# VectorE schedule of the warm-up step: the order of the trig-weight residuals, row maxima, value bias adds and layer-norm normalise

A Trainium2 kernel in raw Bass, reviewed for correctness before it was run.

## The reference

~~~python
import numpy as np
import jax
import jax.numpy as jnp
def _softmax(x, axis=-1):
    return jax.nn.softmax(x, axis=axis)
def _gelu(x):
    return jax.nn.gelu(x, approximate=True)
def _silu(x):
    return jax.nn.silu(x)
def _sigmoid(x):
    return jax.nn.sigmoid(x)
def _layernorm(x, axis=-1, eps=1e-05):
    m = jnp.mean(x, axis=axis, keepdims=True)
    v = jnp.var(x, axis=axis, keepdims=True)
    return (x - m) / jnp.sqrt(v + eps)
def _scatter_add(tgt, idx, src, axis=0):
    return tgt.at[idx].add(src)
def _segment_sum(src, seg, n):
    return jax.ops.segment_sum(src, seg, n)
kernel_name = 'mk_xattn_ffn_d1_seqx_r2_882e9a'
def setup_inputs(seed: int=0):
    np.random.seed(seed)
    _w = jnp.asarray
    def _rec_inputs():
        import jax
        import jax.numpy as jnp
        _rk = jax.random.key(seed)
        x = -0.0002928 + 1 * jax.random.normal(jax.random.fold_in(_rk, 1), (4, 2048, 512), jnp.float32)
        _lenS = 2048 - jax.random.randint(jax.random.fold_in(_rk, 7), (4,), 0, max(1, 2048 // 4) + 1, jnp.int32)
        _lenS2 = 128 - jax.random.randint(jax.random.fold_in(_rk, 8), (4,), 0, max(1, 128 // 4) + 1, jnp.int32)
        _ctx_768P = jax.random.normal(jax.random.fold_in(_rk, 11), (4, 16, 384), jnp.float32)
        _ctx_768c = jax.random.dirichlet(jax.random.fold_in(_rk, 511), 0.3 * jnp.ones((16,), jnp.float32), (4, 128))
        _ctx_768t = jnp.einsum('bsk,bkd->bsd', _ctx_768c, _ctx_768P)
        _ctx_768t = _ctx_768t * jax.lax.rsqrt(jnp.mean(jnp.square(_ctx_768t)) + 1e-12) * 0.953939
        ctx_768 = 2.09791e-05 + 1.00001 * (_ctx_768t + 0.3 * jax.random.normal(jax.random.fold_in(_rk, 611), (4, 128, 384), jnp.float32))
        return (x, ctx_768)
    x, ctx_768 = _rec_inputs()
    def _L0_xattn_setup():
        import jax, jax.numpy as jnp
        import numpy as np
        N_HEADS = 16
        DIMS = 512
        D_CTX = 384
        HEAD = DIMS // N_HEADS
        key = jax.random.key(seed)
        ks = jax.random.split(key, 10)
        s_q = 1.0 / np.sqrt(DIMS)
        s_c = 1.0 / np.sqrt(D_CTX)
        return {'x': jax.random.normal(ks[0], (2, 1024, DIMS), jnp.float32), 'context': jax.random.normal(ks[1], (2, 1024, D_CTX), jnp.float32), 'w_q': jax.random.normal(ks[2], (DIMS, DIMS), jnp.float32) * s_q, 'b_q': jax.random.normal(ks[3], (DIMS,), jnp.float32) * 0.01, 'w_k': jax.random.normal(ks[4], (D_CTX, DIMS), jnp.float32) * s_c, 'b_k': jax.random.normal(ks[5], (DIMS,), jnp.float32) * 0.01, 'w_v': jax.random.normal(ks[6], (D_CTX, DIMS), jnp.float32) * s_c, 'b_v': jax.random.normal(ks[7], (DIMS,), jnp.float32) * 0.01, 'w_o': jax.random.normal(ks[8], (DIMS, DIMS), jnp.float32) * s_q, 'b_o': jax.random.normal(ks[9], (DIMS,), jnp.float32) * 0.01}
    _L0_xattn_all = _L0_xattn_setup()
    _L0_xattn_in = {k: v for k, v in _L0_xattn_all.items() if k in ('w_q', 'b_q', 'w_k', 'b_k', 'w_v', 'b_v', 'w_o', 'b_o')}
    del _L0_xattn_all
    def _L0_ffn_setup():
        import jax, jax.numpy as jnp
        import numpy as np
        INPUT_SIZE = 512
        OUTPUT_SIZE = 512
        key = jax.random.key(seed)
        kx, kt, kp, ktn, kpn = jax.random.split(key, 5)
        x = jax.random.normal(kx, (8, 1024, INPUT_SIZE), dtype=jnp.float32)
        theta = jax.random.normal(kt, (INPUT_SIZE, OUTPUT_SIZE), dtype=jnp.float32) * 0.02
        phi = jax.random.normal(kp, (INPUT_SIZE, OUTPUT_SIZE), dtype=jnp.float32) * 0.02
        theta_noise = jax.random.normal(ktn, (INPUT_SIZE, OUTPUT_SIZE), dtype=jnp.float32) * 0.01
        phi_noise = jax.random.normal(kpn, (INPUT_SIZE, OUTPUT_SIZE), dtype=jnp.float32) * 0.01
        return {'x': x, 'theta': theta, 'phi': phi, 'theta_noise': theta_noise, 'phi_noise': phi_noise}
    _L0_ffn_all = _L0_ffn_setup()
    _L0_ffn_in = {k: v for k, v in _L0_ffn_all.items() if k in ('theta', 'phi', 'theta_noise', 'phi_noise')}
    del _L0_ffn_all
    return {'x': x, 'ctx_768': ctx_768, 'L0_xattn_w_q': _L0_xattn_in['w_q'], 'L0_xattn_b_q': _L0_xattn_in['b_q'], 'L0_xattn_w_k': _L0_xattn_in['w_k'], 'L0_xattn_b_k': _L0_xattn_in['b_k'], 'L0_xattn_w_v': _L0_xattn_in['w_v'], 'L0_xattn_b_v': _L0_xattn_in['b_v'], 'L0_xattn_w_o': _L0_xattn_in['w_o'], 'L0_xattn_b_o': _L0_xattn_in['b_o'], 'L0_ffn_theta': _L0_ffn_in['theta'], 'L0_ffn_phi': _L0_ffn_in['phi'], 'L0_ffn_theta_noise': _L0_ffn_in['theta_noise'], 'L0_ffn_phi_noise': _L0_ffn_in['phi_noise']}
def reference(x, ctx_768, L0_xattn_w_q, L0_xattn_b_q, L0_xattn_w_k, L0_xattn_b_k, L0_xattn_w_v, L0_xattn_b_v, L0_xattn_w_o, L0_xattn_b_o, L0_ffn_theta, L0_ffn_phi, L0_ffn_theta_noise, L0_ffn_phi_noise):
    import jax
    import jax.numpy as jnp
    def _L0_xattn_ref(x, context, w_q, b_q, w_k, b_k, w_v, b_v, w_o, b_o):
        import jax, jax.numpy as jnp
        import numpy as np
        N_HEADS = 16
        DIMS = 512
        D_CTX = 384
        HEAD = DIMS // N_HEADS
        B, Lq, D = x.shape
        q = x @ w_q + b_q
        k = context @ w_k + b_k
        v = context @ w_v + b_v
        q = q.reshape(B, Lq, N_HEADS, HEAD)
        k = k.reshape(B, -1, N_HEADS, HEAD)
        v = v.reshape(B, -1, N_HEADS, HEAD)
        scale = 1.0 / np.sqrt(HEAD).astype(np.float32)
        scores = jnp.einsum('bqhd,bkhd->bhqk', q, k) * scale
        weights = jax.nn.softmax(scores, axis=-1)
        out = jnp.einsum('bhqk,bkhd->bqhd', weights, v).reshape(B, Lq, D)
        return out @ w_o + b_o
    def _L0_ffn_ref(x, theta, phi, theta_noise, phi_noise):
        import jax, jax.numpy as jnp
        import numpy as np
        INPUT_SIZE = 512
        OUTPUT_SIZE = 512
        real = jnp.einsum('bti,io->bto', x, jnp.cos(theta + theta_noise))
        imag = jnp.einsum('bti,io->bto', x, jnp.sin(phi + phi_noise))
        return jnp.sqrt(real * real + imag * imag)
    x = x + _L0_xattn_ref(_layernorm(x, axis=-1), ctx_768, L0_xattn_w_q, L0_xattn_b_q, L0_xattn_w_k, L0_xattn_b_k, L0_xattn_w_v, L0_xattn_b_v, L0_xattn_w_o, L0_xattn_b_o)
    x = x + _L0_ffn_ref(_layernorm(x, axis=-1), L0_ffn_theta, L0_ffn_phi, L0_ffn_theta_noise, L0_ffn_phi_noise)
    return x
_drawn_inputs = setup_inputs
def setup_inputs(seed=0):
    import zlib
    import numpy as np
    out = dict(_drawn_inputs(seed))
    spreads = {}
    factors = {'L0_xattn_b_q': 36.444,
     'L0_xattn_b_k': 64.0,
     'L0_xattn_b_v': 6.792,
     'L0_xattn_b_o': 6.531,
     'L0_ffn_theta': 8.0,
     'L0_ffn_theta_noise': 8.0}
    for name, (base, spread) in spreads.items():
        noise = np.random.default_rng([zlib.crc32(name.encode()), seed]).standard_normal(out[name].shape)
        drawn = base * np.exp(spread * noise) if base else spread * noise
        out[name] = jnp.asarray(drawn.astype(out[name].dtype))
    for name, factor in factors.items():
        out[name] = (out[name] * factor).astype(out[name].dtype)
    return out
~~~

## The kernel before

This version passed the check below.

Parts that the change does not touch are left out, as marked.

~~~python
from contextlib import ExitStack
import concourse.bass as bass
from concourse import mybir
ALU = mybir.AluOpType
ACT = mybir.ActivationFunctionType
AX = mybir.AxisListType
F32 = mybir.dt.float32
F32R = mybir.dt.float32r
P = 128
NB = 4
LQ = 2048
LK = 128
D = 512
DC = 384
NH = 16
HD = D // NH
T = 256
SUB = T // P
NT = NB * LQ // T
FT = D // P
CT = DC // P
HG = P // HD
NG = NH // HG
PAIRS = NH // 2
SCALE = float(HD) ** -0.5
LN_EPS = 1e-5
KROWS = 3 * HD + 1
MAXROW = 3 * HD
PI = 3.14159265358979
TWO_PI_HI = 6.28125
TWO_PI_MID = 0.0019350051879882812
TWO_PI_LO = 2 * PI - TWO_PI_HI - TWO_PI_MID
TWO_PI_PARTS = (TWO_PI_HI, TWO_PI_MID, TWO_PI_LO)
ROUND = 1.5 * 2.0 ** 23
SIN_MAX = 3.1415925
CONSTS = 5
STACK_CONSTS = 2
Q_BANK, WO_BANK, FFN_BANK, MAXT_BANK, TR1_BANK, TR2_BANK = (0, 1), (2, 3), (0, 1, 3, 2), 2, (0, 1), (0, 3)
V_BANK = (2, 3, 2, 3)
EXP_LN_SET = "natural_log_exp_and_others"
ANGLE_TILES = 2 * FT
DVE_ANGLES, DVE_ANGLE_STEPS = (0, 1, 2, 3, 5), 6
POOL_ANGLES, POOL_ANGLE_STEPS = (4, 6, 7), 10
ANGLE_BUFFER = (0, 1, 2, 0, 1, 0, 1, 3)
FIRST = -2
LOOP_FIRST = 2
LOOP_TURNS = 7
LAST = NT + 1
# ... lines 49 to 76 left out
def steps(eng, step):
    for c in range(FIRST, LOOP_FIRST):
        step(Tile(0, c))
    with eng.Fori(0, LOOP_TURNS) as turn:
# ... lines 81 to 84 left out
def xattn_ffn(nc, x, ctx_768, w_q, b_q, w_k, b_k, w_v, b_v, w_o, b_o, theta, phi, theta_noise, phi_noise, out):
    with ExitStack() as stack:
        def sb(name, shape, dt=F32):
            return stack.enter_context(nc.sbuf_tensor(name, shape, dt))
        def ps(name, shape):
            return stack.enter_context(nc.psum_tensor(name, shape, F32))
        def sem(name):
            return stack.enter_context(nc.semaphore(name))
# ... lines 93 to 297 left out
        def _(pool):
# ... lines 299 to 331 left out
            def step(s):
# ... lines 333 to 340 left out
                if done.exists and not is_step(done, NT - 1):
                    wait(pool, root_ready, done, SUB, SUB)
                    for w in range(SUB):
                        pool.tensor_tensor(xres[:, done.batch, w], xres[:, done.batch, w], sq_real[:, w],
                                           ALU.add).then_inc(result_ready, 1)
                if is_step(s, FIRST):
                    add_noise(0)
                if new.exists:
                    inverse_deviation(new, 0, stats1_ready, vareps1_ready, rstd1_ready, xn1_ready)
                if is_step(s, FIRST + 1):
                    add_noise(5)
                if s.exists:
                    inverse_deviation(s, 1, stats2_ready, vareps2_ready, rstd2_ready, xn2_ready)
                if new.exists:
                    if is_step(s, FIRST):
                        add_noise(1)
                        pool.wait_ge(rows_loaded, 32)
# ... lines 358 to 360 left out
                    last.then_inc(xb_ready, 1)
                if is_step(s, FIRST):
                    add_noise(2)
                    add_noise(3)
                    add_noise(4)
                    reduce_angle(4, v_sb[:, NB - 1])
                if is_step(s, FIRST + 1):
                    pool.wait_ge(v_mm, NB)
                    for c in (6, 7):
# ... lines 370 to 373 left out
        def _(act):
# ... lines 375 to 403 left out
            def step(s):
# ... lines 405 to 463 left out
                    act.activation(sq_real, sq_real, ACT.Sqrt).then_inc(root_ready, SUB)
                    if q_tile.exists:
                        act.preload_act_table_set(EXP_LN_SET)
                if q_tile.exists:
                    wait(act, qstack_loaded, s, 16 * 3 * HG, 16 * 3 * HG)
                    wait(act, smax_mm, s, SUB * NG, SUB * NG)
                    for k in range(2):
                        wait(act, q_mm, q_tile, 2, k + 1)
                        for i in range(2):
                            g = 2 * k + i
                            last = act.activation(qt[:, 0, g], gen[:, Q_BANK[k], T * i:T * (i + 1)], ACT.Identity,
                                                  bias=bq_col[:, g:g + 1])
                        last.then_inc(q_hi, 1)
                if is_step(s, FIRST + 1):
                    weights_hi(wo, 2)
                    trig(3)
                    trig(4)
                if is_step(s, 0):
                    trig(5)
                    trig(6)
                    trig(7)
                    act.preload_act_table_set(EXP_LN_SET)
                if t1.exists and not loaded_early(t1):
                    load_x()
                if is_step(s, 1):
                    act.wait_ge(trig_lo, ANGLE_TILES)
                if ffn.exists:
                    square(0)
                if q_tile.exists:
                    wait(act, maxt_mm, q_tile, 1, 1)
                    wait(act, negmax_loaded, s, 16, 16)
                    act.activation(negmax[:], gen[0:NH, MAXT_BANK, 0:T], ACT.Copy, scale=-1.0).then_inc(negmax_ready, 1)
                if ffn.exists:
                    square(1)
                if is_step(s, FIRST):
                    transposed_hi(t1, xt1, TR1_BANK, tr1_mm, xt1_hi)
                    trig(2)
                    act.wait_ge(stack_filled, STACK_CONSTS)
                    act.wait_ge(khi_stacked, 16 * HG)
                if t1.exists:
                    wait(act, smax_mm, q_tile, SUB * NG, SUB * NG)
                    for j in range(HG):
                        last = act.activation(kmask[HD * j:HD * (j + 1), :, j, :],
                                              kstack[0:HD, j, :, t1.batch, :].bitcast(F32), ACT.Copy)
                    last.then_inc(kmask_ready, 1)
                if ffn.exists:
                    square(2)
                if t1.exists and not is_step(s, FIRST):
                    wait(act, q_mm, q_tile, 2, 2)
                    transposed_hi(t1, xt1, TR1_BANK, tr1_mm, xt1_hi)
                if q_tile.exists and starts_early(q_tile):
                    exps(q_tile, 0)
                    exps(q_tile, 1)
                if is_step(ffn, NT - 1):
                    last_roots(0)
                if ffn.exists:
                    square(3)
                if is_step(ffn, NT - 1):
                    last_roots(1)
                if s.exists:
                    wait(act, ffn_mm, ffn, 2 * SUB, 2 * SUB)
                    transposed_hi(s, xt2, TR2_BANK, tr2_mm, xt2_hi, (0,))
                if is_step(s, FIRST + 1):
                    act.preload_act_table_set(EXP_LN_SET)
            steps(act, step)
        @block.vector
        def _(dve):
            def reduce_angle(c):
                y, k = angle_in[c][:, 0], angle_in[c][:, 1]
                offset = angle_offset(c)
                n = DVE_ANGLE_STEPS * DVE_ANGLES.index(c)
                dve.wait_ge(angle_added, c + 1)
                dve.tensor_scalar(k, y, 1.0 / (2 * PI), offset / (2 * PI), ALU.mult, ALU.add).then_inc(dve_angle_step, 1)
                dve.wait_ge(dve_angle_step, n + 1)
                dve.tensor_scalar(k, k, ROUND, ROUND, ALU.add, ALU.subtract).then_inc(dve_angle_step, 1)
                for m, part in enumerate(TWO_PI_PARTS):
                    dve.wait_ge(dve_angle_step, n + 2 + m)
                    dve.scalar_tensor_tensor(y, k, -part, y, ALU.mult, ALU.add).then_inc(dve_angle_step, 1)
                dve.wait_ge(dve_angle_step, n + 5)
                dve.tensor_scalar(y, y, -SIN_MAX - offset, SIN_MAX - offset, ALU.max, ALU.min).then_inc(dve_angle_step, 1)
            def weights_lo(w, n):
                dve.wait_ge(whi_ready, n)
                dve.tensor_tensor(w[:, 1], w_in, w[:, 0].bitcast(F32), ALU.subtract).then_inc(wlo_ready, 1)
            def trig_rest(c):
                _, _, w, f = angle_source(c)
                dve.wait_ge(trig_hi, c + 1)
                dve.tensor_tensor(w[:, 1, f], angle_in[c][:, 0], w[:, 0, f].bitcast(F32),
                                  ALU.subtract).then_inc(trig_lo, 1)
            def values_in(b):
                dve.wait_ge(v_mm, b + 1)
                dve.tensor_tensor(v_sb[:, b], gen[:, V_BANK[b], :], bv_row, ALU.add).then_inc(v_ready, 1)
            def k_lo(g):
                dve.wait_ge(kthi_ready, g + 1)
                dve.scalar_tensor_tensor(kt_lo[:, g].rearrange("p b k -> p (b k)"), gen[:, g, :], bk_col[:, g:g + 1],
                                         kt_hi[:, g].rearrange("p b k -> p (b k)").bitcast(F32),
                                         ALU.add, ALU.subtract).then_inc(ktlo_ready, 1)
            def step(s):
                q_tile, t1, ffn = s + 1, s + 2, s + -1
                def normalise(tile, part, transposed, rstd_ready, ready):
                    wait(dve, rstd_ready, tile, 1, 1)
                    wait(dve, transposed, tile, 2, 0)
                    for w in range(SUB):
                        r = SUB * part + w
                        last = dve.tensor_scalar(xn[:, part, w], xres[:, tile.batch, w], meanvar[:, r, 0:1],
                                                 rstd[:, r:r + 1], ALU.subtract, ALU.mult)
                    last.then_inc(ready, 1)
                def row_stats(tile, part, w, ready, done):
                    wait(dve, ready, tile, SUB, w + 1)
                    dve.bn_stats(stats[:, SUB * part + w], xres[:, tile.batch, w]).then_inc(done, 1)
                def aggregate(tile, part, done, ready):
                    wait(dve, done, tile, SUB, SUB)
                    dve.sem_inc(passed, 1)
                    for w in range(SUB):
                        last = dve.bn_aggr(meanvar[:, SUB * part + w], stats[:, SUB * part + w])
                    last.then_inc(ready, 1)
                def x_stats():
                    dve.wait_ge(x_loaded[t1.batch], 16 * (t1.chunk + 1))
                    for w in range(SUB):
                        dve.bn_stats(stats[:, w], xres[:, t1.batch, w]).then_inc(bn_done, 1)
                    aggregate(t1, 0, bn_done, stats1_ready)
                def residual(w):
                    wait(dve, wo_mm, s, SUB, w + 1)
                    dve.tensor_tensor(xres[:, s.batch, w], gen[:, WO_BANK[w], :], xres[:, s.batch, w],
                                      ALU.add).then_inc(x2_ready, 1)
                def maxima(some):
                    for i in some:
                        w, g = i // NG, i % NG
                        wait(dve, smax_mm, q_tile, SUB * NG, i + 1)
                        dve.tensor_reduce(rowmax[:, w].rearrange("p (j g) -> p g j", g=NG)[:, g],
                                          smax_bank(i).rearrange("p (j k) -> p j k", j=HG),
                                          AX.X, ALU.max).then_inc(max_ready, 1)
                def add_squares(w):
                    wait(dve, sq_done, ffn, 2 * SUB, 2 * w + 2)
                    dve.tensor_tensor(sq_real[:, w], sq_real[:, w], sq_imag, ALU.add).then_inc(sum_ready, 1)
                def last_result(w):
                    wait(dve, root_ready, ffn, SUB, w + 1)
                    dve.tensor_tensor(xres[:, ffn.batch, w], xres[:, ffn.batch, w], sq_real[:, w],
                                      ALU.add).then_inc(result_ready, 1)
                def transposed_lo(tile, xt, banks, hi_done, ready, parts=(0, 1)):
                    for k in parts:
                        wait(dve, hi_done, tile, 2, k + 1)
                        dve.tensor_tensor(xt[:, 1, 2 * k:2 * k + 2].rearrange("p f t -> p (f t)"), gen[:, banks[k], :],
                                          xt[:, 0, 2 * k:2 * k + 2].rearrange("p f t -> p (f t)").bitcast(F32),
                                          ALU.subtract).then_inc(ready, 1)
                if s.exists:
                    wait(dve, wo_mm, s, SUB, 0)
                    def att_hi_part(g):
                        wait(dve, att_done, s, NG, g + 1)
                        dve.tensor_copy(att_t[:, 0, g], att[:, g % 2]).then_inc(att_hi, 1)
                    def att_lo_part(g):
                        wait(dve, att_hi, s, NG, g + 1)
                        dve.tensor_tensor(att_t[:, 1, g], att[:, g % 2], att_t[:, 0, g].bitcast(F32),
                                          ALU.subtract).then_inc(att_ready, 1)
                    for g in range(NG):
                        r, a = rden[:, g % 2], att[:, g % 2]
                        wait(dve, rden_ready, s, NG, g + 1)
                        wait(dve, att_ready, s, NG, g - 1)
                        dve.tensor_tensor(a, values_sums[:, g % 2, 1], r, ALU.mult).then_inc(newton_a, 1)
                        if g > 0:
                            att_hi_part(g - 1)
                        wait(dve, newton_a, s, NG, g + 1)
                        dve.scalar_tensor_tensor(r, a, 2.0, r, ALU.subtract, ALU.mult).then_inc(newton_b, 1)
                        if g > 0:
                            att_lo_part(g - 1)
                        wait(dve, newton_b, s, NG, g + 1)
                        dve.scalar_tensor_tensor(a, values_sums[:, g % 2, 0], -1.0, r, ALU.mult, ALU.mult).then_inc(att_done, 1)
                        if g == 1 and ffn.exists:
                            transposed_lo(ffn, xt2, TR2_BANK, xt2_hi, xt2_ready, (1,))
                    att_hi_part(NG - 1)
                    att_lo_part(NG - 1)
                elif ffn.exists:
                    transposed_lo(ffn, xt2, TR2_BANK, xt2_hi, xt2_ready, (1,))
                if is_step(s, FIRST + 1):
                    dve.wait_ge(rows_loaded, 32)
                    values_in(0)
                if q_tile.exists:
                    for k in range(2):
                        wait(dve, q_hi, q_tile, 2, k + 1)
                        for i in range(2):
                            g = 2 * k + i
                            last = dve.scalar_tensor_tensor(qt[:, 1, g], gen[:, Q_BANK[k], T * i:T * (i + 1)],
                                                            bq_col[:, g:g + 1], qt[:, 0, g].bitcast(F32),
                                                            ALU.add, ALU.subtract)
                        last.then_inc(q_ready, 1)
                if loaded_early(t1) and not is_step(t1, 0):
                    x_stats()
                if s.exists:
                    wait(dve, xb_ready, s, 1, 1)
                    residual(0)
                    row_stats(s, 1, 0, x2_ready, bn2_done)
                if q_tile.exists:
                    wait(dve, maxt_mm, s, 1, 1)
                    if is_step(s, FIRST + 1):
                        values_in(1)
                    maxima(range(2))
                if s.exists:
                    residual(1)
                if q_tile.exists:
                    maxima(range(2, 4))
                    if is_step(s, FIRST + 1):
                        trig_rest(3)
                        values_in(2)
                if s.exists:
                    row_stats(s, 1, 1, x2_ready, bn2_done)
                if q_tile.exists:
                    maxima(range(4, SUB * NG))
                    if is_step(s, FIRST + 1):
                        trig_rest(4)
                        values_in(3)
                if t1.exists and (is_step(t1, 0) or not loaded_early(t1)):
                    x_stats()
                if is_step(s, 0):
                    trig_rest(5)
                    trig_rest(6)
                    trig_rest(7)
                if is_step(s, FIRST):
                    reduce_angle(0)
                    dve.wait_ge(bias_loaded, 32)
                if t1.exists:
                    normalise(t1, 0, tr1_mm, rstd1_ready, xn1_ready)
                if s.exists:
                    aggregate(s, 1, bn2_done, stats2_ready)
                if ffn.exists:
                    add_squares(0)
                if is_step(s, FIRST):
                    k_lo(0)
                    trig_rest(0)
                    k_lo(1)
                    reduce_angle(1)
                    weights_lo(wq, 1)
                    k_lo(2)
                    trig_rest(1)
                    k_lo(3)
                if is_step(s, FIRST + 1):
                    weights_lo(wo, 2)
                if t1.exists:
                    transposed_lo(t1, xt1, TR1_BANK, xt1_hi, xt1_ready)
                if s.exists:
                    normalise(s, 1, tr2_mm, rstd2_ready, xn2_ready)
                if is_step(ffn, NT - 1):
                    last_result(0)
                if ffn.exists:
                    add_squares(1)
                if is_step(ffn, NT - 1):
                    last_result(1)
                if s.exists:
                    transposed_lo(s, xt2, TR2_BANK, xt2_hi, xt2_ready, (0,))
                if is_step(s, FIRST):
                    reduce_angle(2)
                    trig_rest(2)
                    reduce_angle(3)
                if is_step(s, FIRST + 1):
                    reduce_angle(5)
            steps(dve, step)
        @block.tensor
        def _(pe):
            def product3(out_, left, right, k_tiles=range(FT)):
                for f in k_tiles:
                    for n, (a, b) in enumerate(((0, 0), (0, 1), (1, 0))):
                        last = pe.matmul(out_, left(a, f), right(b, f), start=(f == 0 and n == 0),
                                         stop=(f == FT - 1 and n == 2))
                return last
            pe.wait_ge(consts_made, CONSTS)
            pe.wait_ge(ctx_loaded, 16)
            for c in range(CT):
                for b in range(NB):
                    last = pe.transpose(gen[:, c, LK * b:LK * (b + 1)], ctx_in[:, b, P * c:P * (c + 1)], ident[:])
                last.then_inc(ctxt_mm, 1)
            pe.wait_ge(ctxt_ready, CT)
            pe.wait_ge(wk_loaded, 16)
            for g in range(NG):
                for c in range(CT):
                    last = pe.matmul(gen[:, g, :], wk_in[:, c, P * g:P * (g + 1)], ctx_t[c],
                                     start=(c == 0), stop=(c == CT - 1))
                last.then_inc(kt_mm, 1)
            def v_product(b):
                if b == 0:
                    pe.wait_ge(wv_loaded, 16 * CT)
                    pe.wait_ge(ktlo_ready, NG)
                if b >= 2:
                    pe.wait_ge(v_ready, b - 1)
                for c in range(CT):
                    last = pe.matmul(gen[:, V_BANK[b], :], ctx_t[c][:, LK * b:LK * (b + 1)], wv_in[c],
                                     start=(c == 0), stop=(c == CT - 1))
                last.then_inc(v_mm, 1)
            def step(s):
                q_tile, t1, ffn = s + 1, s + 2, s + -1
                def pair_scores(tile, k):
                    g, j0 = k // 2, 2 * (k % 2)
                    if k == 0:
                        wait(pe, qstack_loaded, tile, 16 * 3 * HG, 16 * 3 * HG)
                        wait(pe, negmax_loaded, tile, 16, 16)
                    wait(pe, exp_done, tile, PAIRS, k - 1)
                    for i in range(2):
                        last = pe.matmul(scores[:, k % 2, i], kstack[0:KROWS, j0 + i, g, tile.batch],
                                         qstack[0:KROWS, j0 + i, g], start=True, stop=True)
                    last.then_inc(st_mm, 1)
                def values(g):
                    wait(pe, exp_done, s, PAIRS, 2 * g + 2)
                    wait(pe, att_done, s, NG, g - 1)
                    for part in range(2):
                        for j in range(HG):
                            h = HG * g + j
                            last = pe.matmul(values_sums[HD * j:HD * (j + 1), g % 2, part],
                                             ones[:] if part else v_sb[:, s.batch, HD * h:HD * (h + 1)],
                                             probs[:, (2 * g + j // 2) % 4, j % 2], start=True, stop=True,
                                             tile_position=(0, HD * j))
                    last.then_inc(pv_mm, 1)
                def q_group(g):
                    if not q_tile.exists:
                        return
                    if g == 0:
                        if is_step(q_tile, 0):
                            pe.wait_ge(wlo_ready, 1)
                        wait(pe, xt1_ready, q_tile, 2, 2)
                        wait(pe, xt2_ready, ffn, 2, 1)
                    last = product3(gen[:, Q_BANK[g // 2], T * (g % 2):T * (g % 2 + 1)],
                                    lambda a, f: wq[:, a, f, P * g:P * (g + 1)],
                                    lambda b, f: xt1[:, b, f])
                    if g % 2:
                        last.then_inc(q_mm, 1)
                if is_step(s, 0):
                    pe.wait_ge(kstack_loaded, 16 * 2 * HG)
                    pe.wait_ge(v_ready, NB)
                if s.exists:
                    if not starts_early(s):
                        pair_scores(s, 0)
                        pair_scores(s, 1)
                    for g in range(NG):
                        if g == 2:
                            q_group(0)
                        if g + 1 < NG:
                            pair_scores(s, 2 * g + 2)
                            pair_scores(s, 2 * g + 3)
                        values(g)
                else:
                    if is_step(s, FIRST + 1):
                        v_product(0)
                    q_group(0)
                for g in range(1, NG):
                    q_group(g)
                if is_step(s, FIRST + 1):
                    v_product(1)
                def scores_for_max(some):
                    for i in some:
                        w, g = i // NG, i % NG
                        if i >= 4:
                            wait(pe, max_ready, q_tile, SUB * NG, i - 3)
                        pe.matmul(smax_bank(i), qt[:, 0, g, P * w:P * (w + 1)],
                                  kmask[:, g].rearrange("p j k -> p (j k)"), start=True, stop=True).then_inc(smax_mm, 1)
                def feed_forward(u, k_tiles=range(FT)):
                    w, weights = u // 2, wsin if u % 2 else wcos
                    if is_step(ffn, 0) and u < 2:
                        pe.wait_ge(trig_lo, FT * (u + 1))
                    last = product3(gen[:, FFN_BANK[u], :], lambda a, f: xt2[:, a, f, P * w:P * (w + 1)],
                                    lambda b, f: weights[:, b, f], k_tiles)
                    if FT - 1 in k_tiles:
                        last.then_inc(ffn_mm, 1)
                def transposes(part, banks, done):
                    for k in range(2):
                        for f in (2 * k, 2 * k + 1):
                            for w in range(SUB):
                                at = T * (f % 2) + P * w
                                last = pe.transpose(gen[:, banks[k], at:at + P], xn[:, part, w, P * f:P * (f + 1)], ident[:])
                        last.then_inc(done, 1)
                def output_projection(w):
                    product3(gen[:, WO_BANK[w], :], lambda a, f: att_t[:, a, f, P * w:P * (w + 1)],
                             lambda b, f: wo[:, b, f]).then_inc(wo_mm, 1)
                if ffn.exists and not q_tile.exists:
                    wait(pe, xt2_ready, ffn, 2, 2)
                    wait(pe, sq_done, s + -2, 2 * SUB, 2 * SUB)
                    feed_forward(0)
                    feed_forward(1)
                if s.exists:
                    if is_step(s, 0):
                        pe.wait_ge(wlo_ready, 2)
                    wait(pe, att_ready, s, NG, NG)
                    wait(pe, sq_done, s + -2, 2 * SUB, 2 * SUB)
                    wait(pe, xt2_ready, ffn, 2, 2)
                    output_projection(0)
                if q_tile.exists:
                    wait(pe, kmask_ready, q_tile, 1, 1)
                    wait(pe, q_hi, q_tile, 2, 2)
                    wait(pe, att_done, s, NG, NG)
                    wait(pe, exp_done, s, PAIRS, PAIRS)
                    scores_for_max(range(4))
                if s.exists:
                    output_projection(1)
                if is_step(s, FIRST + 1):
                    v_product(2)
                if q_tile.exists:
                    scores_for_max(range(4, 6))
                    wait(pe, q_ready, q_tile, 2, 2)
                if ffn.exists and q_tile.exists:
                    wait(pe, xt2_ready, ffn, 2, 2)
                    feed_forward(0)
                if q_tile.exists:
                    scores_for_max(range(6, SUB * NG))
                if is_step(s, FIRST + 1):
                    v_product(3)
                    pe.wait_ge(v_ready, 3)
                if ffn.exists and q_tile.exists:
                    feed_forward(1, range(FT - 1))
                if q_tile.exists:
                    wait(pe, max_ready, q_tile, SUB * NG, SUB * NG)
                    wait(pe, x2_ready, s, SUB, 1)
                    for w in range(SUB):
                        last = pe.transpose(gen[0:NH, MAXT_BANK, P * w:P * (w + 1)], rowmax[:, w], ident[:])
                    last.then_inc(maxt_mm, 1)
                if ffn.exists and q_tile.exists:
                    feed_forward(1, range(FT - 1, FT))
                if ffn.exists:
                    wait(pe, x2_ready, s, SUB, SUB)
                    feed_forward(2)
                if is_step(s, FIRST):
                    pe.wait_ge(ktlo_ready, 2)
                if t1.exists:
                    wait(pe, xn1_ready, t1, 1, 1)
                    wait(pe, sq_done, ffn, 2 * SUB, 2)
                    transposes(0, TR1_BANK, tr1_mm)
                if q_tile.exists and starts_early(q_tile):
# ... lines 885 to 897 left out
_INS = ["x", "ctx_768", "L0_xattn_w_q", "L0_xattn_b_q", "L0_xattn_w_k", "L0_xattn_b_k", "L0_xattn_w_v",
        "L0_xattn_b_v", "L0_xattn_w_o", "L0_xattn_b_o", "L0_ffn_theta", "L0_ffn_phi",
        "L0_ffn_theta_noise", "L0_ffn_phi_noise"]
def kernel(**inputs):
# ... lines 902 to 907 left out
    for name in _INS:
        a = _np.ascontiguousarray(inputs[name])
        arrays[f"in_{name}_dram"] = a
        args.append(nc.dram_tensor(f"in_{name}_dram", a.shape, _mybir.dt.from_np(a.dtype), kind="ExternalInput").ap())
    shape = _np.shape(inputs["x"])
    args.append(nc.dram_tensor("out_0_dram", shape, _mybir.dt.float32, kind="ExternalOutput").ap())
# ... lines 914 to 917 left out
~~~

## The change

In the second warm-up step, VectorE computes the low parts of two trig weight tiles (`trig_rest(3)` and `trig_rest(4)`) among the row maxima and the value bias adds. The change issues both after `normalise(t1, 0, ...)`. VectorE then does not stall on ScalarE's `trig(3)` and `trig(4)` while TensorE waits for maxima, values and the normalised tile. The low weight parts are first needed when feed-forward tile 0 starts, two steps later.

~~~diff
--- before.py
+++ after.py
@@ -660,16 +660,14 @@
                     residual(1)
                 if q_tile.exists:
                     maxima(range(2, 4))
                     if is_step(s, FIRST + 1):
-                        trig_rest(3)
                         values_in(2)
                 if s.exists:
                     row_stats(s, 1, 1, x2_ready, bn2_done)
                 if q_tile.exists:
                     maxima(range(4, SUB * NG))
                     if is_step(s, FIRST + 1):
-                        trig_rest(4)
                         values_in(3)
                 if t1.exists and (is_step(t1, 0) or not loaded_early(t1)):
                     x_stats()
                 if is_step(s, 0):
@@ -680,8 +678,11 @@
                     reduce_angle(0)
                     dve.wait_ge(bias_loaded, 32)
                 if t1.exists:
                     normalise(t1, 0, tr1_mm, rstd1_ready, xn1_ready)
+                if is_step(s, FIRST + 1):
+                    trig_rest(3)
+                    trig_rest(4)
                 if s.exists:
                     aggregate(s, 1, bn2_done, stats2_ready)
                 if ffn.exists:
                     add_squares(0)
~~~

## The check

The check is the build for the chip, then a run in the instruction-level simulator with its race detector on. The run must end, and the outputs must be finite and agree with the reference within bounds. The ways it can end:

A. it passes
B. a data race: two accesses to the same memory (SBUF, PSUM or DRAM) that nothing orders, a PSUM bank conflict among them
C. a semaphore race: a wait that different increments can meet, or an increment or clear that is not ordered with a wait and can change what the wait sees
D. deadlock or hang: instructions wait on each other for ever, whether the build finds the cycle, the simulator stops, or the run times out
E. NaN or inf turns up in an output or on the way
F. wrong values: finite, but they differ from the reference by more than the check allows
G. a read of memory that was never written or still holds another tile's data, or an access out of bounds
H. the build refuses the kernel: no space, an operand or instruction that the hardware rules do not allow, or a check of the builder such as low-precision accumulation
I. the chip stops the program with an error

## The review, before the run

Only step -1 (`FIRST + 1`) changes: `q_tile` = 0, `t1` = 1, and neither `s` nor `ffn` exists. VectorE's order is now `values_in(0)`, the q low parts, `x_stats()` of tile 1, `values_in(1)`, maxima 0–3, `values_in(2)`, maxima 4–7, `values_in(3)`, `normalise(1)`, `trig_rest(3)`, `trig_rest(4)`, `weights_lo(wo, 2)`.

**Counts.** `trig_lo` is still raised in the order 0 to 7: 0–2 in step -2, 3–4 in step -1, 5–7 in step 0. The visible waits, `pe.wait_ge(trig_lo, FT * (u + 1))` (4 and 8) and ScalarE's wait for `ANGLE_TILES` = 8, are both in step 1. `trig_hi` still needs 4 and 5. `dve_angle_step` numbering is untouched, because no `reduce_angle` call moved. Safe.

**Deadlock.** `ANGLE_BUFFER` gives angles 3 and 5 buffer 0, and angles 4 and 6 buffer 1. GpSimd's `add_noise(5)`, or the load behind it, must therefore wait for `trig_rest(3)`.
- GpSimd runs `inverse_deviation(new, 0, ...)` before `add_noise(5)`, so `normalise(1)` gets its `rstd1_ready` without `trig_lo` 4 or 5.
- VectorE's `reduce_angle(5)` stays at the end of the step, behind both residuals.
- ScalarE's `trig(3)` and `trig(4)` come after `q_hi` and do not need `normalise(1)`.
- TensorE's maxima and value products do not wait on `trig_lo`.

No cycle is visible. The hidden DMA issue order is the remaining doubt.

**Buffer reuse through `trig_lo`.** The two residuals now read `angle_in[3]` and `angle_in[4]` later. A next writer that waits on `trig_lo` 4 or 5 simply waits longer.

**PSUM.** `V_BANK` is (2, 3, 2, 3). `v_product(2)` and `v_product(3)` wait for `v_ready` 1 and 2, and TensorE waits for `v_ready` 3 before the row-max transposes reuse bank 2. The moved instructions touch no PSUM. Safe.

**`v_sb[:, 3]`: the place that deserves the least trust.** At the end of step -2 GpSimd runs `reduce_angle(4, v_sb[:, NB - 1])`. Its second argument lends out value slice 3 as scratch for a 10-step reduction. In step -1 VectorE's `values_in(3)` writes the same slice: `dve.tensor_tensor(v_sb[:, b], gen[:, V_BANK[b], :], bv_row, ALU.add)`.

Before the change the order came indirectly. `trig_rest(4)` stood just ahead of `values_in(3)` and waited for `trig_hi` >= 5. ScalarE raises that in `trig(4)`, which must follow GpSimd's reduction of angle 4. In-order VectorE issue then put `values_in(3)` behind the reduction.

After the change `values_in(3)` waits only for `v_mm` >= 4. A replacement path would have to come from one of these:
- **`v_product(3)` on TensorE.** It follows waits on `v_ready`, `max_ready`, `q_ready`, `q_hi`, `kmask_ready`, `wlo_ready`, `xt1_ready`, `ktlo_ready` and `wv_loaded`, among others. ScalarE raises `q_hi` ahead of `trig(4)`, and tile 0's `kmask_ready` in step -2. The VectorE ones lead back to VectorE itself.
- **VectorE's own waits on GpSimd.** The latest is `angle_added` >= 4 in `reduce_angle(3)`. It proves `add_noise(3)`, which precedes `add_noise(4)` and `reduce_angle(4)`.
- **`rstd1_ready` for tile 1.** GpSimd raises it after the reduction, but `normalise(1)` stands after `values_in(3)`.
- **`rows_loaded`.** GpSimd waits for it before the reduction, so it proves nothing about it.

None closes the gap. The Trainium skill ("Trainium Architecture — The Big Picture") says that engines run independent instruction streams ordered only through semaphores. The scratch reads and writes are therefore unordered with VectorE's write. GpSimd may well finish first in time, but no semaphore proves it. If the overlap did occur, angle 4 or batch 3's values would be corrupted.

**Numerics, shapes, dtypes.** The arithmetic and operands are unchanged.

A: 13%, B: 77%, C: 2%, D: 4%, E: 0.5%, F: 2%, G: 1%, H: 0.3%, I: 0.2%.

Forecast: B.

## The result

The version failed with a data race.

~~~text
RaceCondition: Single-core race (core 0)
WRITE(v_sb) without proper synchronization with prior op READ(v_sb) which is Pool instruction #31, but this WRITE is only synchronized with Pool instructions through #21.
Prior Instruction I-391 :  PL TensorTensor wait:S[pool_angle_step]>=8 out=[dt.float32@xres_set+3072:[[4096, 128], [1, 512]]] in=[dt.float32@xres_set+3072:[[4096, 128], [1, 512]], dt.float32@v_sb_set+1536:[[2048, 128], [1, 512]]] op=AluOpType.add  update:S[pool_angle_step]++1
Current Instruction I-1641 : DVE TensorTensor wait:S[v_mm]>=4 out=[dt.float32@v_sb_set+1536:[[2048, 128], [1, 512]]] in=[dt.float32@gen_set+1536:[[2048, 128], [1, 512]], dt.float32@att_set:[[512, 128], [1, 512]]] op=AluOpType.add  update:S[v_ready]++1
~~~

## The repair

A later version passed the same check. Against the failing version:

~~~diff
--- before.py
+++ after.py
@@ -639,55 +639,55 @@
                 if q_tile.exists:
                     for k in range(2):
                         wait(dve, q_hi, q_tile, 2, k + 1)
                         for i in range(2):
                             g = 2 * k + i
                             last = dve.scalar_tensor_tensor(qt[:, 1, g], gen[:, Q_BANK[k], T * i:T * (i + 1)],
                                                             bq_col[:, g:g + 1], qt[:, 0, g].bitcast(F32),
                                                             ALU.add, ALU.subtract)
                         last.then_inc(q_ready, 1)
-                if loaded_early(t1) and not is_step(t1, 0):
+                if is_step(t1, 2):
                     x_stats()
                 if s.exists:
                     wait(dve, xb_ready, s, 1, 1)
                     residual(0)
                     row_stats(s, 1, 0, x2_ready, bn2_done)
                 if q_tile.exists:
                     wait(dve, maxt_mm, s, 1, 1)
                     if is_step(s, FIRST + 1):
                         values_in(1)
                     maxima(range(2))
                 if s.exists:
                     residual(1)
                 if q_tile.exists:
                     maxima(range(2, 4))
                     if is_step(s, FIRST + 1):
+                        trig_rest(3)
+                        x_stats()
                         values_in(2)
                 if s.exists:
                     row_stats(s, 1, 1, x2_ready, bn2_done)
                 if q_tile.exists:
                     maxima(range(4, SUB * NG))
                     if is_step(s, FIRST + 1):
+                        trig_rest(4)
                         values_in(3)
                 if t1.exists and (is_step(t1, 0) or not loaded_early(t1)):
                     x_stats()
                 if is_step(s, 0):
                     trig_rest(5)
                     trig_rest(6)
                     trig_rest(7)
                 if is_step(s, FIRST):
                     reduce_angle(0)
                     dve.wait_ge(bias_loaded, 32)
                 if t1.exists:
                     normalise(t1, 0, tr1_mm, rstd1_ready, xn1_ready)
-                if is_step(s, FIRST + 1):
-                    trig_rest(3)
-                    trig_rest(4)
                 if s.exists:
                     aggregate(s, 1, bn2_done, stats2_ready)
                 if ffn.exists:
                     add_squares(0)
                 if is_step(s, FIRST):
                     k_lo(0)
                     trig_rest(0)
                     k_lo(1)
                     reduce_angle(1)
~~~

## Which parts matter

Each of these was run through the same check:

- only the part of the repair at lines 664 to 664 (from `values_in(2)`) of the failing version: failed with a data race ("RaceCondition: Single-core race (core 0) / WRITE(stats) without proper synchronization with prior op READ(stats) which is DVE instruction #48, but this WRITE is only synchronized with DVE instructions through #47. / Prior Instruction I-1618 : DVE BNStatsAggregate out=[dt.float32@meanvar_set:[[8, 128], [1, 2]]] in=[dt.float32@stats_set:[[24, 128], [1, 6]]] ")
- only the part of the repair at lines 670 to 670 (from `values_in(3)`) of the failing version: failed with a data race ("RaceCondition: Single-core race (core 0) / READ(squares) without proper synchronization with prior op WRITE(squares) that updates angle5_loaded to 16, but this READ only waited on angle5_loaded >= 0. The prior op is SDMA packets on HWDGE queue of SP (qSPDynamicHW) engines 0,1,2,3,4,5,6,7,8,9,10,11,12,13,14,15 (#42 on engine 0). / Prior Instruction I-103 :  SP DMACopy wait:S[trig_lo]>=4 out=[dt.float32@squares_set:[[1536, 128], [1, 512]]] in=[dt.float32@in_L0_ffn_phi_dram_set+65536:[[512, 128], [1, 512]]] queue=qSPDynamicHW mode=Copy oob_is_err=True cce_o")
- the repair without its part at lines 648 to 648 (from `if loaded_early(t1) and not is_step(t1, 0):`) of the failing version: failed with a data race ("RaceCondition: Single-core race (core 0) / WRITE(stats) without proper synchronization with prior op READ(stats) which is DVE instruction #48, but this WRITE is only synchronized with DVE instructions through #47. / Prior Instruction I-1618 : DVE BNStatsAggregate out=[dt.float32@meanvar_set:[[8, 128], [1, 2]]] in=[dt.float32@stats_set:[[24, 128], [1, 6]]] ")
- the repair without its part at lines 664 to 664 (from `values_in(2)`) of the failing version: deadlocked ("DeadlockException: Deadlock detected! / simulate(): machine quiescent with 29 timeline(s) still parked — deadlock: /   core 0 I-112: parked on SemWait { wait: SyncWait { sync_type: semaphore, id: 134, ant_name: Some("trig_lo"), wait_mode: sem_ge_imm, wait_value: Some(5), wait_reg: None }, receive_overhead_ns: 0 }")
- the repair without its part at lines 682 to 684 (from `if is_step(s, FIRST + 1):`) of the failing version: failed with a data race ("RaceCondition: Single-core race (core 0) / READ(squares) without proper synchronization with prior op WRITE(squares) that updates angle5_loaded to 16, but this READ only waited on angle5_loaded >= 0. The prior op is SDMA packets on HWDGE queue of SP (qSPDynamicHW) engines 0,1,2,3,4,5,6,7,8,9,10,11,12,13,14,15 (#42 on engine 0). / Prior Instruction I-103 :  SP DMACopy wait:S[trig_lo]>=4 out=[dt.float32@squares_set:[[1536, 128], [1, 512]]] in=[dt.float32@in_L0_ffn_phi_dram_set+65536:[[512, 128], [1, 512]]] queue=qSPDynamicHW mode=Copy oob_is_err=True cce_o")
- only the part of the repair at lines 648 to 648 (from `if loaded_early(t1) and not is_step(t1, 0):`) of the failing version: failed with a data race, as before

## Why

**The fault.** Value slice 3 has two users in the warm-up.

- At the end of step -2, GpSimd runs `reduce_angle(4, v_sb[:, NB - 1])`, which uses the slice as scratch.
- In step -1, VectorE's `values_in(3)` writes the same slice and waits only with `dve.wait_ge(v_mm, b + 1)`, here `v_mm` >= 4.

Before the change, `trig_rest(4)` stood just ahead of `values_in(3)`. Its `dve.wait_ge(trig_hi, c + 1)` put VectorE behind ScalarE's `trig(4)`, and so behind GpSimd's reduction of angle 4. Moving both residuals behind `normalise(t1, 0, ...)` moved that wait past the write.

**The message.** `v_sb_set+1536` is slice 3 (3 × 512). The prior reader is a Pool add waiting for `pool_angle_step` >= 8, within the ten steps of angle 4, GpSimd's first angle. The writer is the VectorE add with `wait:S[v_mm]>=4`.

VectorE is "only synchronized with Pool instructions through #21", and the read is #31. If each step is one instruction waiting on its predecessor, #31 is step nine, #23 is step one, #22 is `add_noise(4)` and #21 is `add_noise(3)`. That last is what `reduce_angle(3)` proves with `angle_added` >= 4. The body of GpSimd's `reduce_angle` is left out, so this count is an inference.

**What cures it.** `trig_rest(4)` ahead of `values_in(3)` restores a real semaphore chain, so it is a cure and not a silencing. Alone it is not enough, because `trig_lo` counts in angle order:

- **Only line 670:** `trig_rest(4)` raises `trig_lo` from 3 to 4, and this releases the SP load of angle 5 into `squares`. The late `trig_rest(3)` still has to read `squares`, hence that race. No `v_sb` race was reported first, though `values_in(3)` comes earlier in VectorE's order.
- **Repair without 682–684:** the leftover late `trig_rest(3)` meets the same load, and the same race is reported.

So, if the residuals are to restore the order, `trig_rest(3)` must come back first, `trig_rest(4)` second, and the late pair must go.

**What has nothing to do with it.** The `x_stats()` move, meaning line 648 and the `x_stats()` call at 664, is a separate rescheduling. The version before the change passed without it. Its two halves only need each other:

- **Only 664, or the repair without 648:** both leave tile 1's statistics computed twice in step -1. The second `bn_stats` may then write `stats` before the earlier `bn_aggr` is known to have read it.
- **Only 648:** removes tile 1's early statistics and leaves a data race, "as before". Its message is not printed.
- **Repair without 664:** lacks both `trig_rest(3)` and tile 1's `x_stats()`. In VectorE's order the early residuals reach only `trig_lo` = 4, and `normalise` of tile 1 stands before step 0's `trig_rest(5)`. It waits for `rstd1_ready`, which GpSimd derives from the missing statistics. I-112 stays parked on `trig_lo` >= 5. The run does not tell which omission alone would deadlock.

**Smallest repair.** Undo the change, which is the version that passed. Keeping the residuals late and adding `dve.wait_ge(trig_hi, 5)` before `values_in(3)` should also order the slice (not run).

The evidence does not settle whether the accesses ever overlap in time, nor whether other races lie behind the first one reported.

## On a chip

It could do harm: if VectorE's write landed before GpSimd's last scratch read, angle 4 could be wrong, and a later GpSimd scratch write would damage batch 3's values. This rests on the code and on the Trainium skill ("Trainium Architecture — The Big Picture"), which calls unsynchronised concurrent access by independent engines a real hazard. Nothing shown says whether the timing on a chip ever lets the two meet.

## The review in hindsight

The review was right in letter and place. The deciding step was to read the second argument of `reduce_angle(4, v_sb[:, NB - 1])` as a loan of value slice 3, and then to ask what still ordered `values_in(3)` behind it once `trig_rest(4)` had moved.

It then went through the possible replacement paths one at a time. Its remark that the latest VectorE wait on GpSimd is `angle_added` >= 4, proving only `add_noise(3)`, fits the tool's "through #21" against #31, if the steps are numbered as inferred above.

It also noted that `rstd1_ready` for tile 1 would prove the order but comes too late, since `normalise(1)` stands after `values_in(3)`. No real flaw shows. The link from `trig(4)` back to the reduction lies in lines left out, and the passing version before the change supports it.

## What to carry to other kernels

An instruction that carries a semaphore wait also orders everything behind it on its in-order engine. Before moving it later, list the instructions it used to precede and check what each reads and overwrites, above all buffers lent out as scratch during warm-up.

When a counting semaphore stands for "item n done", keep its increments in item order and exactly once each. Here `trig_rest(4)` put back ahead of `trig_rest(3)` released a load before that buffer's last read, and a leftover extra copy of `trig_rest(3)` read the buffer after it had been given to that load. Both runs raced on `squares`.
